# A change to a kernel

A Trainium2 kernel in raw Bass. Each change is traced through the code before it is run; then its result is given, and at the end why.

## The inputs

From the reference program:

~~~python
kernel_name = 'mk_decoder_preln_d1_seqx_r4_d7d0c3'
~~~

The reference program's inputs, by name, type and shape:

~~~text
x: float32 [16, 256, 256]
ctx_1024: float32 [16, 256, 256]
L0_attn_Wq: float32 [256, 256]
L0_attn_Wk: float32 [256, 256]
L0_attn_Wv: float32 [256, 256]
L0_attn_Wo: float32 [256, 256]
L0_attn_omega: float32 [128, 64]
L0_attn_W1: float32 [256, 1024]
L0_attn_b1: float32 [1024]
L0_attn_W2: float32 [1024, 256]
L0_attn_b2: float32 [256]
L0_attn_gamma: float32 [256]
L0_attn_beta: float32 [256]
L0_xattn_edge_index: int32 [2, 16]
L0_xattn_Wq: float32 [256, 256]
L0_xattn_bq: float32 [256]
L0_xattn_Wk: float32 [256, 256]
L0_xattn_bk: float32 [256]
L0_xattn_Wv: float32 [256, 256]
L0_xattn_bv: float32 [256]
L0_ffn_Wg: float32 [16, 256]
L0_ffn_W1: float32 [16, 256, 176]
L0_ffn_W2: float32 [16, 176, 256]
L0_ffn_W3: float32 [16, 256, 176]
~~~

## The kernel

This version passes the check below. Parts that the changes do not touch are left out, as marked.

~~~python
from contextlib import ExitStack
import concourse.bass as bass
from concourse import mybir
F32 = mybir.dt.float32
F32R = mybir.dt.float32r
I32 = mybir.dt.int32
BF16 = mybir.dt.bfloat16
ALU = mybir.AluOpType
ACT = mybir.ActivationFunctionType
AX_X = mybir.AxisListType.X
P = 128
LN_EPS = 1e-5
ATTN_LN_EPS = 1e6
FEAT_EPS = 1e-6
def decoder(nc, x, ctxT, WqT, WkT, Wv, Wo, omegaT, W1, b1, W2, b2, gamma, beta,
            xWqT, xbq, xWkT, xbk, xWvT, xbv, WgT, E1, E3, E2, out):
    NSEQ, S, D = x.shape
    DC = D // P
    TS = S // P
    NT = NSEQ * TS
# ... lines 21 to 24 left out
    NE = WgT.shape[1]
# ... lines 26 to 28 left out
    TOPK = 2
    SLOT_TILES = NT * TOPK + NE
    NASSIGN = NT * P * TOPK
    SCORE_SCALE = float(D) ** -0.5
    PHI_SCALE = float(M) ** -0.5
    PROJ_SCALE = float(DH) ** -0.25
# ... lines 35 to 37 left out
    assert SLOT_TILES <= P and SLOT_TILES % 16 == 0 and IR <= LO and LO + IR <= P
    RW = D + 16
    EXPERT_ROWS = NT * P
    ROW_TILES = NE * NT + 1
    row_dram = nc.dram_tensor("expert_rows", (ROW_TILES * P, RW), F32, kind="Internal").ap()
    row_tiles = row_dram.rearrange("(t p) w -> p t w", p=P)
    row_bands = row_dram[0:NE * EXPERT_ROWS, :].rearrange("(e k p q) w -> p k e (q w)", e=NE, k=NSEQ, p=P)
    sum_dram = nc.dram_tensor("row_sums", (NT * P + SLOT_TILES * P, D), F32, kind="Internal").ap()
    x_v = x.rearrange("b (t p) d -> p (b t) d", p=P)
    ctx_v = ctxT.rearrange("b (c p) s -> p b c s", p=P)
    GB = 8
    ADDING = 3
    DUMP = SLOT_TILES * P
    sum_v = sum_dram[DUMP:DUMP + NT * P, :].rearrange("(t p) d -> p t d", p=P)
    COPIES = 16
    sum_parts = sum_dram[DUMP:DUMP + NT * P, :].rearrange("(n p q) d -> n p (q d)", n=COPIES, p=P)
    out_parts = out.rearrange("b s d -> (b s) d").rearrange("(n p q) d -> n p (q d)", n=COPIES, p=P)
    with ExitStack() as stack:
        def sb(name, shape, dt=F32):
            return stack.enter_context(nc.sbuf_tensor(name, shape, dt))
        def sem(name):
            return stack.enter_context(nc.semaphore(name))
        X = sb("X", [P, NT, D])
        wg_sb = sb("wg_sb", [P, DC, NE])
# ... lines 62 to 70 left out
        ident = sb("ident", [P, P])
        mask = sb("mask", [P, ATW])
        before = sb("before", [P, P])
# ... lines 74 to 79 left out
        back = sb("back", [P, TS, NE])
        part_no = sb("part_no", [P, 1])
        place0 = sb("place0", [P, NE])
        row_no = sb("row_no", [P, NT])
        rows = sb("rows", [P, TS, TOPK, RW])
        zero_rows = sb("zero_rows", [P, TS * RW])
        dump_no = sb("dump_no", [P, SLOT_TILES])
        logits, eq, masked, upto = (sb(n, [P, TS, NE]) for n in ("logits", "eq", "masked", "upto"))
        oh = sb("oh", [P, TS, NE], BF16)
        hot = sb("hot", [P, TOPK, TS, NE])
        best, pick = sb("best", [P, TOPK, TS]), sb("pick", [P, TOPK, TS])
        counts = sb("counts", [P, 2 * TS, NE])
        carry = sb("carry", [P, TS, NE])
        sums = sb("sums", [P, TOPK, TS, NE])
        place_i = sb("place_i", [P, 2, TOPK, TS], I32)
# ... lines 95 to 104 left out
        rsum = sb("rsum", [P, TS])
        gap, egap, gden = (sb(n, [P, TS]) for n in ("gap", "egap", "gden"))
        need_i, need_s = sb("need_i", [P, NE], I32), sb("need_s", [P, NE], I32)
        total, need, cum_a, cum_b, ended, ended_need = (sb(n, [P, NE]) for n in (
            "total", "need", "cum_a", "cum_b", "ended", "ended_need"))
        expert_of_tile, first_tile, row_f, row_g = (sb(n, [P, 1]) for n in (
            "expert_of_tile", "first_tile", "row_f", "row_g"))
        silu_first = sb("silu_first", [P, 1])
# ... lines 113 to 121 stand in the diff
        def pair(name, n):
            return tuple(sb1(f"{name}_{part}", [P, n], F32R)[:, :] for part in ("hi", "lo"))
        def cut(tiles, pattern, **sizes):
            return tuple(t.rearrange(pattern, **sizes) for t in tiles)
        wq, wk = (cut(pair(n, DC * H * M), "p (c n) -> p c n", c=DC) for n in ("wq", "wk"))
        wv, wo = (cut(pair(n, DC * D), "p (c n) -> p c n", c=DC) for n in ("wv", "wo"))
        phi = sb1("phi", [P, 4, H, M])
        qpT = sb1("qpT", [P, H, S])
# ... lines 130 to 132 left out
        assert DC * NE * 2 * INTER <= attn_cols
# ... lines 134 to 157 left out
        assert TS * TOPK * RW <= 4 * S + TS * H * V1W
        rows_last = relu_v1[:, 0:TS * TOPK * RW].rearrange("p (t j w) -> p t j w", t=TS, j=TOPK)
        aT = phi[:, :, :, :].rearrange("p g h m -> p (g h m)")[:, 0:H * ATW].rearrange("p (h s) -> p h s", h=H)
        early_scope.close()
        QE = NE // 4
        e13_sb = sb("e13_sb", [P, DC, NE, 2 * INTER])
        assert attn_cols == DC * NE * 2 * INTER + QE * D
        e2_tmp_a = sb("e2_tmp_a", [P, QE, D], F32R)
        e2a = tuple(sb(f"e2a_{part}", [P, NE, D], F32R)[:, :, :] for part in ("hi", "lo"))
        e2b = sb("e2b", [P, NE, D], F32R)[:, :, :]
        e2_tmp = (e2_tmp_a, sb("e2_tmp_b", [P, QE, D], F32R))
        assert freed_cols == attn_cols + 3 * NE * D + QE * D
        narrow = sb("narrow", [P, 17 * 512])
        place = [0]
        def carve(n):
            place[0] += n
# ... lines 174 to 179 stand in the diff
        hid = carve(2 * 2 * P).rearrange("p (u i) -> p u i", u=2)
        hidT = tuple(sb(f"hidT_{part}", [P, 2, 2, P], F32R)[:, :, :, :] for part in ("hi", "lo"))
        sidx = sb("sidx", [P, GB], I32)
        ps = stack.enter_context(nc.psum_tensor("ps", [P, 8, 512], F32))
        fuse_loaded, attn_loaded, ffn_loaded, cross_loaded = (sem(n) for n in (
            "fuse_loaded", "attn_loaded", "ffn_loaded", "cross_loaded"))
        em_loaded, e2_loaded = sem("em_loaded"), sem("e2_loaded")
# ... lines 187 to 220 left out
        xn3T_ps, xn3T_ready = sem("xn3T_ps"), sem("xn3T_ready")
        logit_ps, logit_ready = sem("logit_ps"), sem("logit_ready")
        chosen, gated = sem("chosen"), sem("gated")
        ranked = sem("ranked")
        routed = sem("routed")
        (zeros_ready, zeroed, oh_ready, rank_ps, counts_ready, hot_used, place_ready, placed,
         gap_ready, egap_ready, row_ready, expert_ps, plan_ready) = (sem(n) for n in (
# ... lines 228 to 233 stand in the diff
            "xgT_ps", "xgT_ready", "e13_ps", "silu_ready", "hid_ready"))
        hidT_ps, hidT_hi, hidT_ready, e2_ps, yg_ready = (sem(n) for n in (
            "hidT_ps", "hidT_hi_ready", "hidT_ready", "e2_ps", "yg_ready"))
        x2_stored, gates_ready, may_add, out_stored = (sem(n) for n in (
            "x2_stored", "gates_ready", "may_add", "out_stored"))
        held = sem("held")
        N_CONST = 19
# ... lines 241 to 243 left out
        def hold(eng, s, value):
            eng.wait_ge(s, value)
            eng.sem_inc(held)
        def in_turns(eng, turn):
            for i in range(3):
                turn(i, i, i - 1 if i >= 1 else None, i - 2 if i >= 2 else None, None, i + 1)
            with eng.Fori(3, NSEQ - 1) as i:
                turn(i, i, i - 1, i - 2, i - 3, i + 1)
            turn(NSEQ - 1, NSEQ - 1, NSEQ - 2, NSEQ - 3, NSEQ - 4, None)
            turn(NSEQ, None, NSEQ - 1, NSEQ - 2, NSEQ - 3, None)
            turn(NSEQ + 1, None, None, NSEQ - 1, NSEQ - 2, None)
            turn(NSEQ + 2, None, None, None, NSEQ - 1, None)
        def in_groups(step, eng, begin=None):
            for u in range(GB):
                step(u, u, False)
            with eng.Fori(0, (SLOT_TILES // GB - 2) // 2) as g:
# ... lines 260 to 265 left out
            for u in range(GB):
                step(SLOT_TILES - GB + u, u, True)
        def first(n):
            return isinstance(n, int) and n == 0
        def tiles_of(seq):
            return bass.ds(seq * TS, TS)
        block = stack.enter_context(nc.Block())
        @block.sync
        def _(sp):
            def load(dst, src, s):
                sp.dma_start(dst, src).then_inc(s, 16)
            def load_x(n):
                if not first(n):
                    sp.wait_ge(x_loaded, n * 16)
                sp.dma_start(X[:, tiles_of(n), :], x_v[:, tiles_of(n), :]).then_inc(x_loaded, 16)
# ... lines 281 to 301 left out
            sp.wait_ge(zeros_ready, 1)
            sp.dma_start(row_tiles[:, ROW_TILES - 1, :], zero_rows[:, 0:RW]).then_inc(zeroed, 16)
            def clear_band(k):
                hold(sp, zeroed, (k + 1) * 16)
                sp.dma_start(row_bands[:, bass.ds(k, 1), :, :].rearrange("p k e w -> p (k e) w"),
                             zero_rows[:, :].unsqueeze(1).broadcast_to([P, NE, TS * RW])).then_inc(zeroed, 16)
            def load_experts_up():
                sp.wait_ge(wo_ps, NSEQ)
# ... lines 310 to 313 left out
            def load_experts_down():
                sp.wait_ge(w2_ps, NSEQ)
                load(e2a[1].bitcast(F32), E2[:, 0:P, :].rearrange("e p d -> p e d"), e2_loaded)
                sp.wait_ge(e2b_zero, 1)
                for lo in (0, LO):
                    load(e2b[lo:lo + IR].bitcast(F32), E2[:, P:INTER, :].rearrange("e p d -> p e d"), e2_loaded)
            def turn(i, a, f, b, r, nxt):
                last_ffn = isinstance(i, int) and i == NSEQ
# ... lines 322 to 327 left out
                if b is not None:
                    if not (isinstance(b, int) and b == NSEQ - 1):
                        sp.wait_ge(ctx_ready, b + 1)
                        sp.dma_start(ctx_raw, ctx_v[:, bass.ds(b + 1, 1), :, :]
                                     .rearrange("p b c s -> p (b c) s")).then_inc(ctx_loaded, 16)
                    if last_ffn:
                        load_experts_down()
                    sp.wait_ge(x2_ready, b + 1)
# ... lines 336 to 352 stand in the diff
            for u in range(GB):
# ... lines 354 to 361 stand in the diff
            pool.memset(ones[:, :], 1.0).then_inc(blank, 1)
            pool.memset(halfneg[:, :], -0.5).then_inc(const_ready, 1)
            pool.memset(eps_ln[:, :], LN_EPS).then_inc(const_ready, 1)
            pool.memset(eps_attn[:, :], ATTN_LN_EPS).then_inc(const_ready, 1)
            pool.memset(feat_eps[:, :], FEAT_EPS).then_inc(const_ready, 1)
            pool.memset(v1[:, :, :, DH:V1W], 1.0).then_inc(const_ready, 1)
            pool.memset(mask[:, :], 1.0).then_inc(blank, 1)
            pool.wait_ge(blank, 2)
            pool.affine_select(out=ident[:, :], in_=ones[:, :], compare_op=ALU.is_equal, fill=0.0, base=0,
# ... lines 371 to 373 left out
            for lo in (0, S):
                pool.affine_select(out=mask[:, lo:lo + P], in_=mask[:, lo:lo + P], compare_op=ALU.is_ge, fill=0.0,
                                   base=0, pattern=[[1, P]], channel_multiplier=-1).then_inc(const_ready, 1)
            fl = {"allow_small_or_imprecise_dtypes": True}
            pool.iota(back[:, :, :], pattern=[[0, TS], [-1, NE]], base=NE, channel_multiplier=0, **fl)\
                .then_inc(const_ready, 1)
            pool.iota(part_no[:, :], pattern=[[1, 1]], base=0, channel_multiplier=1, **fl).then_inc(const_ready, 1)
            for c in (place0[:, :], carry[:, 0, :]):
                pool.iota(c, pattern=[[NT * P, NE]], base=0, channel_multiplier=0, **fl).then_inc(const_ready, 1)
            pool.iota(row_no[:, :], pattern=[[P, NT]], base=DUMP, channel_multiplier=1, **fl).then_inc(const_ready, 1)
            pool.iota(dump_no[:, :], pattern=[[P, SLOT_TILES]], base=0, channel_multiplier=1, **fl)\
                .then_inc(const_ready, 1)
            pool.iota(round_of[:, :].rearrange("p (g u) -> p g u", u=GB), pattern=[[16, SLOT_TILES // GB], [0, GB]],
                      base=16, channel_multiplier=0, **fl).then_inc(const_ready, 1)
            pool.memset(zero_rows[:, :], 0.0).then_inc(zeros_ready, 1)
            pool.memset(rows[:, :, :, D + 2:RW], 0.0).then_inc(const_ready, 1)
# ... lines 390 to 393 left out
            def root(n, seq, eps):
                pool.wait_ge(mv_ready[n], seq + 1)
                pool.tensor_tensor(veps[:, n, :], mv[:, n, :, 1], eps[:, :], ALU.add).then_inc(veps_ready[n], 1)
                pool.wait_ge(veps_ready[n], seq + 1)
                pool.tensor_tensor(rstd[:, n, :], veps[:, n, :], halfneg[:, :], ALU.pow).then_inc(rstd_ready[n], 1)
            def add_bias(seq, row, after, done):
                hold(pool, after, seq + 1)
                xs = X[:, tiles_of(seq), :]
                pool.tensor_tensor(xs, xs, row[:, :].unsqueeze(1).broadcast_to([P, TS, D]), ALU.add).then_inc(done, 1)
            def split_ctx(seq):
                hold(pool, ctx_loaded, (seq + 1) * 16)
                pool.tensor_copy(ctx[0], ctx_raw).then_inc(ctx_hi, 1)
                hold(pool, ctx_hi, seq + 1)
                pool.tensor_tensor(ctx[1], ctx_raw, ctx[0].bitcast(F32), ALU.subtract).then_inc(ctx_ready, 1)
            RANK_STEPS = 3 + 4
            def place_rows(r):
                step = [0]
                def then(ins):
                    step[0] += 1
                    ins.then_inc(ranked, 1)
                    pool.wait_ge(ranked, r * RANK_STEPS + step[0])
                own = isinstance(r, int) and r == NSEQ - 1
                pool.wait_ge(counts_ready, r + 1)
                then(pool.tensor_tensor(carry[:, 1, :], carry[:, 0, :], counts[:, TS, :], ALU.add))
                then(pool.tensor_tensor(upto[:, :, :], carry[:, :, :], counts[:, 0:TS, :], ALU.add))
                then(pool.tensor_tensor(carry[:, 0, :], carry[:, 1, :], counts[:, TS + 1, :], ALU.add))
                for j in range(TOPK):
                    last = pool.tensor_tensor(sums[:, j, :, :], hot[:, j, :, :], upto[:, :, :], ALU.mult)
                last.then_inc(hot_used, 1)
                pool.wait_ge(hot_used, r + 1)
                n = NE
                while n > 1:
                    n //= 2
                    then(pool.tensor_tensor(sums[:, :, :, 0:n], sums[:, :, :, 0:n], sums[:, :, :, n:2 * n], ALU.add))
                pool.sem_inc(held)
                pool.tensor_copy(place_i[:, int(own), :, :], sums[:, :, :, 0]).then_inc(place_ready, 1)
            def keep_rows(r):
                own = isinstance(r, int) and r == NSEQ - 1
                kept = rows_last if own else rows
                if not first(r) and not own:
                    hold(pool, placed, r * 16 * TOPK * TS)
                hold(pool, xn3_ready, r + 1)
                pool.tensor_copy(kept[:, :, :, D], row_no[:, tiles_of(r)].unsqueeze(2).broadcast_to([P, TS, TOPK]))
                pool.tensor_copy(kept[:, :, :, 0:D], xn3.unsqueeze(2).broadcast_to([P, TS, TOPK, D]))\
                    .then_inc(rows_kept, 1)
            def store_rows(r):
                own = isinstance(r, int) and r == NSEQ - 1
                kept = rows_last if own else rows
                hold(pool, place_ready, r + 1)
                hold(pool, rows_kept, r + 1)
                hold(pool, gates_ready, r + 1)
                hold(pool, zeroed, (r + 2) * 16)
                for j in range(TOPK):
                    for t in range(TS):
                        pool.indirect_dma_start(row_dram, bass.IndirectOffsetOnAxis(place_i[:, int(own), j, t:t + 1], 0),
                                                kept[:, t, j, :], None).then_inc(placed, 16)
            def turn(i, a, f, b, r, nxt):
                if a is not None:
                    hold(pool, xn_ready, a + 1)
                    if not first(a):
                        hold(pool, y_ready, a)
# ... lines 455 to 465 left out
                if isinstance(i, int) and i == 1:
# ... lines 467 to 470 left out
                if b is not None:
                    add_bias(b, bv_sb, xn2_ready, xbv_ready)
                    if not (isinstance(b, int) and b == NSEQ - 1):
                        hold(pool, v2_ps, b + 1)
                        pool.wait_ge(score_ps, b + 1)
                        split_ctx(b + 1)
                last_ffn = isinstance(i, int) and i == NSEQ
                last_cross = isinstance(i, int) and i == NSEQ + 1
# ... lines 479 to 497 left out
                if last_ffn:
                    pool.wait_ge(w2_ps, NSEQ)
# ... lines 500 to 502 left out
                    place_rows(r)
                    store_rows(r)
            root(0, 0, eps_ln)
            pool.wait_ge(ffn_loaded, 16 * 6)
            pool.wait_ge(cross_loaded, 16 * 7)
            in_turns(pool, turn)
            for u in range(GB):
# ... lines 510 to 515 stand in the diff
                hold(pool, may_add, s + 1)
                pool.indirect_dma_start(sum_dram, bass.IndirectOffsetOnAxis(sidx[:, u:u + 1], 0), yg[:, u, :], None,
                                        compute_op=ALU.add).then_inc(scattered[u], 16)
            in_groups(lambda s, u, last: scatter(s, u), pool)
        @block.tensor
        def _(pe):
            def mm(out_, lhsT, rhs, start=True, stop=True):
                return pe.matmul(out_, lhsT, rhs, start=start, stop=stop)
            def turn_tiles(bank, src):
                for c in range(DC):
                    for t in range(TS):
                        lo = c * S + t * P
                        last = pe.transpose(ps[:, bank, lo:lo + P], src[:, t, c * P:(c + 1) * P], ident[:, :])
                return last
            def mm3(out_, lhsT, rhs, at_l, at_r, start, stop):
                mm(out_, lhsT[0][at_l], rhs[0][at_r], start, False)
                mm(out_, lhsT[0][at_l], rhs[1][at_r], False, False)
                return mm(out_, lhsT[1][at_l], rhs[0][at_r], False, stop)
# ... lines 534 to 547 left out
            def fuse(n):
                for c in range(DC):
                    for h in range(H):
                        lo = n * H * D + h * D + c * P
                        last = mm(ps[:, 2 * n + c, h * M:(h + 1) * M], raw_wT[:, lo:lo + P], raw_wT[:, 2 * H * D:])
                    last.then_inc(fused_ps, 1)
            def beta_w1(lo, hi):
                for ff in range(lo, hi):
                    for c in range(DC):
                        last = mm(ps[:, 4, ff:ff + 1], raw_w1[:, c, ff * P:(ff + 1) * P], bet_sb[:, c:c + 1],
                                  c == 0, c == DC - 1)
                return last
            def turn_cross_weights():
                pe.wait_ge(cross_loaded, 16 * 7)
                for bank, raw in ((6, raw_xq), (7, raw_xk)):
                    for e in range(DC):
                        for c in range(DC):
                            lo = e * D + c * P
                            last = pe.transpose(ps[:, bank, lo:lo + P], raw[:, c, e * P:(e + 1) * P], ident[:, :])
                    last.then_inc(cross_w_ps, 1)
            def score_weights():
                pe.wait_ge(cross_w_ready, 3)
                for c in range(DC):
                    for e in range(DC):
                        mm(ps[:, 6, c * D:(c + 1) * D], nat_q[:, e, c * P:(c + 1) * P], nat_k[:, e, :],
                           e == 0, e == DC - 1)
                for c in range(DC):
                    for e in range(DC):
                        mm(ps[:, 7, D + c:D + c + 1], nat_k[:, e, c * P:(c + 1) * P], bq_sb[:, e:e + 1],
                           e == 0, e == DC - 1)
                for t in range(TS):
                    for e in range(DC):
                        mm(ps[:, 7, D + DC + t:D + DC + t + 1], bk_rows[:, e, :], bq_sb[:, e:e + 1],
                           e == 0, e == DC - 1)
                for e in range(DC):
                    last = mm(ps[:, 7, 0:D], bk_rows[:, e, :], nat_q[:, e, :], e == 0, e == DC - 1)
# ... lines 584 to 590 left out
            def router(b, bank):
                pe.wait_ge(xn3T_ready, b + 1)
                for t in range(TS):
                    for c in range(DC):
                        last = mm(ps[:, bank, t * NE:(t + 1) * NE], xn3T[:, c, t * P:(t + 1) * P], wg_sb[:, c, :],
                                  c == 0, c == DC - 1)
                last.then_inc(logit_ps, 1)
            def turn(i, a, f, b, r, nxt):
                last_ffn = isinstance(i, int) and i == NSEQ
                last_cross = isinstance(i, int) and i == NSEQ + 1
# ... lines 601 to 655 left out
                def count_choices():
# ... lines 657 to 660 left out
                    mm(ps[:, 5, 0:TS * NE], before_01[:, :], oh_rows)
                    mm(ps[:, 5, TS * NE:2 * TS * NE], ones_01[:, :], oh_rows).then_inc(rank_ps, 1)
# ... lines 663 to 696 left out
                def turn_phi(g0, done):
                    pe.wait_ge(phi_ready, a * 4 + (g0 + 2))
                    for h in range(H):
                        for t in range(TS):
                            last = pe.transpose(ps[:, g0 + h // 2, h % 2 * S + t * P:h % 2 * S + (t + 1) * P],
                                                phi[:, g0 + t, h, :], ident[:, :])
# ... lines 703 to 711 left out
                if a is not None:
                    pe.wait_ge(qpT_ready, a + 1)
                    pe.wait_ge(kpT_ready, a + 1)
                    for h in range(H):
                        mm(ps[:, h, 0:S], kpT[:, h, 0:P], qpT[:, h, :])
                        mm(ps[:, h, S:ATW], kpT[:, h, P:S], qpT[:, h, P:S]).then_inc(aT_ps, 1)
                if f is not None and not last_ffn:
                    ffn_out(1, 0, FC // 2)
                if a is not None:
                    pe.wait_ge(v1_ready, a + 1)
                    for h in range(H):
                        pe.wait_ge(aT_ready, a * 4 + (h + 1 if h > 1 else 2))
                        col = slice(h * V1W, (h + 1) * V1W)
                        mm(ps[:, 0, col], aT[:, h, 0:P], v1[:, 0, h, :])
                        mm(ps[:, 1, col], aT[:, h, P:S], v1[:, 0, h, :], True, False)
                        last = mm(ps[:, 1, col], aT[:, h, S:ATW], v1[:, 1, h, :], False, True)
# ... lines 728 to 762 left out
            pe.wait_ge(row_ready, 1)
            mm(ps[0:1, 1, 0:P], expert_of_tile[:, :], ident[:, :])
            mm(ps[0:1, 1, P:2 * P], row_g[:, :], ident[:, :]).then_inc(expert_ps, 1)
            pe.wait_ge(em_loaded, 16 * 4)
            pe.wait_ge(e2_ready, 8)
            pe.wait_ge(plan_ready, 1)
            expert_at = {}
            def expert_of(s, u, keep):
                e = expert_at.pop(u, None)
                if e is None:
                    e = nc.values_load_multi_w_load_instructions(
                        expert_i[0:1, bass.ds(s, 1)], engines=[mybir.EngineType.PE], min_val=0, max_val=NE - 1,
                        skip_runtime_bounds_check_because="VectorE limits the expert numbers to 0..NE-1")[1][0]
# ... lines 776 to 778 left out
            def turn_rows(s, u):
                pe.wait_ge(rows_loaded[u], (s - u) * PER + 16)
                for c in range(DC):
                    last = pe.transpose(ps[:, u % 2, c * P:(c + 1) * P], xg[:, u, c * P:(c + 1) * P], ident[:, :])
                last.then_inc(xgT_ps, 1)
            def up(s, u):
                e = expert_of(s, u, True)
                pe.wait_ge(xgT_ready, s + 1)
                for c in range(DC):
                    last = mm(ps[:, 2 + u % 2, 0:2 * INTER], xgT[:, u % 2, c, :],
                              e13_sb[:, c, bass.ds(e, 1), :].rearrange("p e i -> p (e i)"), c == 0, c == DC - 1)
                last.then_inc(e13_ps, 1)
            def turn_hidden(s, u):
                pe.wait_ge(hid_ready, s + 1)
                for c in range(2):
                    last = pe.transpose(ps[:, 4 + u % 2, c * P:(c + 1) * P], hid[:, u % 2, c * P:(c + 1) * P],
                                        ident[:, :])
                last.then_inc(hidT_ps, 1)
            def down(s, u):
                e = expert_of(s, u, False)
                if not (isinstance(s, int) and s < 2):
                    pe.wait_ge(yg_ready, s - 1)
                pe.wait_ge(hidT_hi, s + 1)
                def part(hid_part, c, w, rows, start, stop):
                    return mm(ps[:, 6 + u % 2, 0:D], hidT[hid_part][0:rows, u % 2, c, :],
                              w[0:rows, bass.ds(e, 1), :].rearrange("p e d -> p (e d)"), start, stop)
                part(0, 0, e2a[0], P, True, False)
                part(0, 0, e2a[1], P, False, False)
                part(0, 1, e2b, LO + IR, False, False)
                pe.wait_ge(hidT_ready, s + 1)
                part(1, 0, e2a[0], P, False, False)
                part(1, 1, e2b, LO + IR, False, True).then_inc(e2_ps, 1)
            turn_rows(0, 0)
# ... lines 812 to 817 stand in the diff
                    up(s + 1, (u + 1) % GB)
                if not first(s):
                    down(s - 1, (u - 1) % GB)
                turn_hidden(s, u)
            in_groups(slot_tiles, pe, expert_at.clear)
            down(SLOT_TILES - 1, GB - 1)
        @block.scalar
        def _(act):
# ... lines 826 to 859 left out
            def turn(i, a, f, b, r, nxt):
                last_ffn = isinstance(i, int) and i == NSEQ
                last_cross = isinstance(i, int) and i == NSEQ + 1
                last_turn = isinstance(i, int) and i == NSEQ + 2
# ... lines 864 to 923 left out
                def choice_counts(seq):
# ... lines 925 to 929 left out
                    copy(counts[:, :, :].rearrange("p n e -> p (n e)"), ps[:, 5, 0:2 * TS * NE])\
# ... lines 931 to 979 left out
                    for q in range(4):
                        part = slice(q * QE, (q + 1) * QE)
                        last = copy(e2b[0:IR, part, :], e2b[0:IR, part, :].bitcast(F32))
                    last.then_inc(e2_hi, 1)
            in_turns(act, turn)
            act.activation(silu_first[:, :], feat_eps[:, :], ACT.Silu)
            for q in range(2, 4):
# ... lines 987 to 999 stand in the diff
                if not (isinstance(s, int) and s < 2):
                    act.wait_ge(hid_ready, s - 1)
                act.wait_ge(e13_ps, s + 1)
                act.activation(silu[:, u % 2, :], ps[:, 2 + u % 2, 0:INTER], ACT.Silu).then_inc(silu_ready, 1)
            def hidden_hi(s, u):
                if not (isinstance(s, int) and s < 2):
                    act.wait_ge(e2_ps, s - 1)
                act.wait_ge(hidT_ps, s + 1)
                copy(hidT[0][:, u % 2], ps[:, 4 + u % 2, 0:2 * P].rearrange("p (c s) -> p c s", c=2))\
                    .then_inc(hidT_hi, 1)
            def rows_out(s, u):
                if not (isinstance(s, int) and s < GB):
                    act.wait_ge(scattered[u], (s - u) * PER + 16)
# ... lines 1013 to 1020 stand in the diff
                    gate_half(s + 1, (u + 1) % GB)
                if not first(s):
                    rows_out(s - 1, (u - 1) % GB)
                hidden_hi(s, u)
                if not (first(s) or last and u):
                    load_rows(s + GB - 1, (u - 1) % GB)
            in_groups(slot_tiles, act)
# ... lines 1028 to 1035 stand in the diff
            def bank(n):
                return ps[:, n, :].rearrange("p (a b) -> p a b", a=2)
            def x_tile(seq, t):
                return X[:, bass.ds(seq * TS + t, 1), :].rearrange("p t d -> p (t d)")
            def ln_stats(n, seq, src):
                for t in range(TS):
                    last = dve.bn_stats(stat[:, n, t, :], src(t))
                last.then_inc(stat_ready[n], 1)
                hold(dve, stat_ready[n], seq + 1)
# ... lines 1045 to 1047 left out
            def ln_apply(n, seq, src, dst, done):
                dve.wait_ge(mv_ready[n], seq + 1)
                dve.wait_ge(rstd_ready[n], seq + 1)
                for t in range(TS):
                    last = dve.tensor_scalar(dst[:, t, :], src(t), mv[:, n, t, 0:1], rstd[:, n, t:t + 1],
                                             ALU.subtract, ALU.mult)
# ... lines 1054 to 1057 left out
            def rest_biased(dst, whole, bias, hi, waits, value, done):
                dve.wait_ge(waits, value)
                for c in range(DC):
                    last = dve.scalar_tensor_tensor(dst[:, c, :], whole[:, c, :], bias[:, c:c + 1],
                                                    hi[:, c, :].bitcast(F32), ALU.add, ALU.subtract)
                last.then_inc(done, 1)
            dve.wait_ge(const_ready, N_CONST)
            hold(dve, x_loaded, 16)
# ... lines 1066 to 1069 left out
            def rest_fused(n, w):
                for c in range(DC):
                    dve.wait_ge(split_hi, 2 + 2 * n + c + 1)
                    dve.scalar_tensor_tensor(w[1][:, c, :], ps[:, 2 * n + c, :], PROJ_SCALE,
                                             w[0][:, c, :].bitcast(F32), ALU.mult, ALU.subtract).then_inc(split_lo, 1)
# ... lines 1075 to 1079 left out
            for c in range(DC):
                dve.wait_ge(split_hi, N_ATTN_SPLIT + (c + 1))
                dve.scalar_tensor_tensor(w1[1][:, c, :], raw_w1[:, c, :], gam_sb[:, c:c + 1],
                                         w1[0][:, c, :].bitcast(F32), ALU.mult, ALU.subtract).then_inc(split_lo, 1)
# ... lines 1084 to 1092 left out
            def choose(r, j, scores):
                step = [j * 5]
                def then(ins):
                    step[0] += 1
                    ins.then_inc(chosen, 1)
                    dve.wait_ge(chosen, r * CHOICE_STEPS + step[0])
                then(dve.tensor_reduce(best[:, j, :], scores[:, :, :], AX_X, ALU.max))
                for t in range(TS):
                    last = dve.scalar_tensor_tensor(eq[:, t, :], scores[:, t, :], best[:, j, t:t + 1], back[:, t, :],
                                                    ALU.is_equal, ALU.mult)
                then(last)
                then(dve.tensor_reduce(pick[:, j, :], eq[:, :, :], AX_X, ALU.max))
                then(dve.tensor_tensor(hot[:, j], back[:, :, :], pick[:, j, :].unsqueeze(2).broadcast_to([P, TS, NE]),
                                       ALU.is_equal))
                if j == 0:
                    then(dve.scalar_tensor_tensor(masked[:, :, :], hot[:, 0], -3e38, scores[:, :, :],
                                                  ALU.mult, ALU.add))
            def gates(r):
                step = [r * 2]
                def then(ins):
                    step[0] += 1
                    ins.then_inc(gated, 1)
                    dve.wait_ge(gated, step[0])
                then(dve.tensor_scalar(gden[:, :], egap[:, :], 1.0, None, ALU.add))
                own = isinstance(r, int) and r == NSEQ - 1
                kept = rows_last if own else rows
                if not first(r) and not own:
                    hold(dve, placed, r * 16 * TOPK * TS)
                then(dve.reciprocal(kept[:, :, 0, D + 1], gden[:, :]))
                dve.tensor_tensor(kept[:, :, 1, D + 1], kept[:, :, 0, D + 1], egap[:, :], ALU.mult)\
                    .then_inc(gates_ready, 1)
            def logits_in(b, bank_no):
                hold(dve, logit_ps, b + 1)
                dve.tensor_copy(logits[:, :, :], ps[:, bank_no, 0:TS * NE].rearrange("p (t e) -> p t e", e=NE))\
                    .then_inc(logit_ready, 1)
            def first_sum(f):
# ... lines 1129 to 1131 left out
                dve.tensor_tensor(xs, bank(4), xs, ALU.add).then_inc(x1_ready, 1)
                hold(dve, x1_ready, f + 1)
                ln_stats(2, f, lambda t: x_tile(f, t))
            def turn(i, a, f, b, r, nxt):
                last_ffn = isinstance(i, int) and i == NSEQ
                last_cross = isinstance(i, int) and i == NSEQ + 1
# ... lines 1138 to 1168 left out
                if b is not None:
                    dve.wait_ge(xn2_ready, b + 1)
                    for t in range(TS):
                        last = dve.scalar_tensor_tensor(xrow_full[:, t, :], xn2[:, t, :], 1.0, wrow[:, :],
                                                        ALU.mult, ALU.mult, accum_out=xrow[:, t:t + 1])
                    last.then_inc(shifted, 1)
                    dve.wait_ge(shifted, b * 4 + 1)
                    dve.tensor_tensor(row_bias[:, :], xrow[:, :], brow_sb[:, :], ALU.add).then_inc(shifted, 1)
# ... lines 1177 to 1182 left out
                    dve.tensor_tensor(snmax[:, :], row_max_of[:, :], row_bias[:, :], ALU.add).then_inc(snmax_ready, 1)
# ... lines 1184 to 1191 left out
                if r is not None:
                    choose(r, 1, masked)
                    dve.tensor_tensor(oh[:, :, :], hot[:, 0], hot[:, 1], ALU.add).then_inc(oh_ready, 1)
# ... lines 1195 to 1209 left out
                if first(i):
                    dve.wait_ge(cross_loaded, 16 * 7)
                    for c in range(DC):
                        last = dve.tensor_scalar(bk_rows[:, c, :], ones[:, :], bk_sb[:, c:c + 1], None, ALU.mult)
# ... lines 1214 to 1218 left out
                if a is not None:
                    for n in range(2):
                        dve.wait_ge(kpT_ps, a * 2 + (n + 1))
                        last = dve.tensor_scalar(kpT[:, 2 * n:2 * n + 2, :], bank(2 + n), PHI_SCALE, FEAT_EPS,
                                                 ALU.mult, ALU.add)
                    last.then_inc(kpT_ready, 1)
                if nxt is not None:
                    hold(dve, x_loaded, (nxt + 1) * 16)
# ... lines 1227 to 1229 left out
                if b is not None:
# ... lines 1231 to 1233 left out
                    for t in range(TS):
                        last = dve.scalar_tensor_tensor(x_tile(b, t), bank(6)[:, t, :], rsum[:, t:t + 1], x_tile(b, t),
                                                        ALU.mult, ALU.add)
                    last.then_inc(x2_ready, 1)
                if a is not None:
                    for h in range(H):
                        dve.wait_ge(aT_ps, a * 4 + (h + 1))
                        dve.tensor_tensor(aT[:, h, :], ps[:, h, 0:ATW], mask[:, :], ALU.mult).then_inc(aT_ready, 1)
                if b is not None:
                    hold(dve, x2_ready, b + 1)
# ... lines 1244 to 1253 left out
                if a is not None:
                    num = ps[:, 0:TS, 0:H * V1W].rearrange("p t (h d) -> p t h d", h=H)
                    dve.wait_ge(num_ps, a + 1)
                    dve.tensor_scalar(den[:, :, :], num[:, :, :, DH], FEAT_EPS, None, ALU.add).then_inc(den_ready, 1)
# ... lines 1258 to 1260 left out
                    dve.tensor_tensor(attn.rearrange("p t (h d) -> p t h d", h=H), num[:, :, :, 0:DH],
                                      rden[:, :, :].unsqueeze(3).broadcast_to([P, TS, H, DH]), ALU.mult)\
# ... lines 1263 to 1270 left out
                if a is not None:
                    dve.wait_ge(wo_ps, a + 1)
                    dve.wait_ge(xn_kept, a + 1)
                    dve.tensor_tensor(y, bank(3), xn, ALU.add).then_inc(y_ready, 1)
                    hold(dve, y_ready, a + 1)
# ... lines 1276 to 1278 left out
                if first(i):
                    dve.wait_ge(b1_ps, 1)
                    dve.tensor_tensor(b1_sb[:, :], ps[:, 4, 0:FC], b1_sb[:, :], ALU.add).then_inc(b1_ready, 1)
                    dve.wait_ge(cross_w_ps, 3)
                    for row, at in ((bg_sb, slice(D, D + DC)), (brow_sb, slice(D + DC, D + DC + TS)), (wrow, slice(0, D))):
                        dve.tensor_scalar(row[:, :], ps[:, 7, at], SCORE_SCALE, None, ALU.mult).then_inc(split_lo, 1)
                    dve.wait_ge(split_hi, N_ATTN_SPLIT + 6)
                    dve.scalar_tensor_tensor(xwq[1], bank(6), SCORE_SCALE, xwq[0].bitcast(F32),
                                             ALU.mult, ALU.subtract).then_inc(split_lo, 1)
# ... lines 1288 to 1291 left out
            def then(ins):
                steps[0] += 1
                ins.then_inc(routed, 1)
                dve.wait_ge(routed, steps[0])
            dve.wait_ge(hot_used, NSEQ)
            then(dve.tensor_tensor(total[:, :], carry[:, 0, :], place0[:, :], ALU.subtract))
            then(dve.tensor_scalar(need_i[:, :], total[:, :], float(P - 1), None, ALU.add))
            then(dve.tensor_scalar(need_s[:, :], need_i[:, :], 7, None, ALU.logical_shift_right))
            then(dve.tensor_copy(need[:, :], need_s[:, :]))
            cum, cbufs, n = need, (cum_a, cum_b), 1
            while n < NE:
                dst = cbufs[0]
                cbufs = cbufs[::-1]
                dve.tensor_copy(dst[:, 0:n], cum[:, 0:n])
                then(dve.tensor_tensor(dst[:, n:], cum[:, n:], cum[:, 0:NE - n], ALU.add))
                cum, n = dst, 2 * n
            then(dve.tensor_scalar(ended[:, :], cum[:, :], part_no[:, :], None, ALU.is_le))
            dve.tensor_tensor(ended_need[:, :], ended[:, :], need[:, :], ALU.mult)
            then(dve.tensor_reduce(expert_of_tile[:, :], ended[:, :], AX_X, ALU.add))
            then(dve.tensor_reduce(first_tile[:, :], ended_need[:, :], AX_X, ALU.add))
# ... lines 1312 to 1331 stand in the diff
                    .then_inc(xgT_ready, 1)
            def product(s, u):
                dve.wait_ge(silu_ready, s + 1)
                dve.tensor_tensor(hid[:, u % 2, 0:INTER], ps[:, 2 + u % 2, INTER:2 * INTER], silu[:, u % 2, :],
                                  ALU.mult)
                dve.tensor_tensor(hid[:, u % 2, P + LO:LO + INTER], ps[:, 2 + u % 2, INTER + P:2 * INTER],
                                  silu[:, u % 2, P:INTER], ALU.mult).then_inc(hid_ready, 1)
            def hidden_in(s, u):
# ... lines 1340 to 1342 left out
            def scatter_index(s, u):
                if not (isinstance(s, int) and s < GB):
                    hold(dve, scattered[u], (s - u) * PER + 16)
                dve.tensor_tensor(sidx[:, u:u + 1], xg[:, u, D:D + 1], dump_no[:, bass.ds(s, 1)], ALU.max)\
                    .then_inc(sidx_ready, 1)
            dve.wait_ge(hid_zero, 1)
            rows_in(0, 0)
            rows_in(1, 1)
            product(0, 0)
            def slot_tiles(s, u, last):
                if not (last and u + 2 >= GB):
                    rows_in(s + 2, (u + 2) % GB)
                if not (last and u + 1 >= GB):
# ... lines 1356 to 1361 stand in the diff
    import concourse.bacc as bacc
    from concourse.bass_utils import run_bass_kernel_spmd
    def flat(name):
        return np.ascontiguousarray(inputs[name])
    def turned(name, axes=None):
        return np.ascontiguousarray(np.transpose(inputs[name], axes))
    def by_partition(name):
# ... lines 1369 to 1401 left out
~~~

## The check

Each version is built for the chip and then run in the instruction-level simulator with its race detector on. The run must end, and the outputs must be finite and agree with the reference within bounds. A version can fail by a data race, a semaphore race, a deadlock, NaN or inf, wrong values, a read of memory that it has not written, or a refusal by the build. The simulator fills memory that was never written with NaN and refuses most reads of bytes that still belong to an earlier tile.

## Change 1, to the kernel above

~~~diff
--- before.py
+++ after.py
@@ -113,9 +113,14 @@
         tile_i = sb("tile_i", [1, SLOT_TILES], I32)
         expert_i = sb("expert_i", [1, SLOT_TILES], I32)
         round_of = sb("round_of", [1, SLOT_TILES])
-        other_expert = sb("other_expert", [1, 2, SLOT_TILES])
+        other_expert, meeting = (sb(n, [1, ADDING - 1, SLOT_TILES]) for n in ("other_expert", "meeting"))
+        real, no_last, last_row = (sb(n, [1, SLOT_TILES]) for n in ("real", "no_last", "last_row"))
+        real_late = sb("real_late", [1, GB])
+        landed_need = sb("landed_need", [1, GB], I32)
+        row_c = sb("row_c", [P, 1])
+        edge_i = sb("edge_i", [P, 2], I32)
         first_round = sb("first_round", [16, GB, GB])
-        added_need = sb("added_need", [1, 2, SLOT_TILES], I32)
+        added_need = sb("added_need", [1, ADDING, SLOT_TILES], I32)
         early_scope = ExitStack()
         def sb1(name, shape, dt=F32, scope=early_scope):
             return scope.enter_context(nc.sbuf_tensor(name, shape, dt))
@@ -174,6 +179,7 @@
             return narrow[:, place[0] - n:place[0]]
         PER = 16 // GB
         xg = carve(GB * RW).rearrange("p (u w) -> p u w", u=GB)
+        edge = carve(2 * RW).rearrange("p (o w) -> p o w", o=2)
         yg = carve(GB * D).rearrange("p (u d) -> p u d", u=GB)
         xgT = carve(2 * D).rearrange("p (u c s) -> p u c s", u=2, c=DC)
         silu = carve(2 * INTER).rearrange("p (u i) -> p u i", u=2)
@@ -228,6 +234,8 @@
              "zeros_ready", "zeroed", "oh_ready", "rank_ps", "counts_ready", "hot_used",
              "place_ready", "placed", "gap_ready", "egap_ready", "row_ready", "expert_ps", "plan_ready"))
         sidx_ready = sem("sidx_ready")
+        edges_ready, edges_loaded, edge_ps, ranges_ready = (sem(n) for n in (
+            "edges_ready", "edges_loaded", "edge_ps", "ranges_ready"))
         rows_loaded = [sem(f"rows_loaded{u}") for u in range(GB)]
         scattered = [sem(f"scattered{u}") for u in range(GB)]
         xgT_ps, xgT_ready, e13_ps, silu_ready, hid_ready = (sem(n) for n in (
@@ -336,17 +344,27 @@
                     sp.dma_start(sum_v[:, tiles_of(b), :], X[:, tiles_of(b), :]).then_inc(x2_stored, 16)
             in_turns(sp, turn)
             sp.wait_ge(x2_stored, 16 * NSEQ)
+            sp.wait_ge(zeroed, 16 * (NSEQ + 1))
             sp.wait_ge(plan_ready, 1)
+            sp.wait_ge(placed, NSEQ * 16 * TOPK * TS)
+            for s in range(GB):
+                tile = sp.value_load(tile_i[0:1, bass.ds(s, 1)], min_val=0, max_val=ROW_TILES - 1)
+                sp.dma_start(xg[:, s, :], row_tiles[:, bass.ds(tile, 1), :].rearrange("p t w -> p (t w)"))\
+                    .then_inc(rows_loaded[s], 16)
             def rows_added(s, u):
                 return (s - u) * PER + 16 * 2
+            def need_of(k, s):
+                return sp.value_load(added_need[0:1, k - 1, bass.ds(s, 1)], min_val=16,
+                                     max_val=16 * (SLOT_TILES // GB + 1))
             def slot_tiles(s, u, last):
                 early = s if isinstance(s, int) and s < ADDING else ADDING
-                if early == ADDING:
+                if isinstance(s, int) and s == 1:
+                    sp.wait_ge(ranges_ready, 1)
+                if early == ADDING and not last:
                     v = (u - ADDING) % GB
                     hold(sp, scattered[v], rows_added(s - ADDING, v))
-                near = range(1, min(early, ADDING - 1) + 1)
-                needs = [sp.value_load(added_need[0:1, k - 1, bass.ds(s, 1)], min_val=16,
-                                       max_val=16 * (SLOT_TILES // GB + 1)) for k in near]
+                near = range(1, (ADDING if last else min(early, ADDING - 1)) + 1)
+                needs = [need_of(k, s) for k in near]
                 for k, need in zip(near, needs):
                     hold(sp, scattered[(u - k) % GB], need)
                 sp.sem_inc(may_add)
@@ -354,8 +372,10 @@
                 sp.wait_ge(scattered[u], 16)
             in_groups(slot_tiles, sp)
             for u in range(GB):
-                sp.wait_ge(scattered[u], 16 * (SLOT_TILES // GB + 1))
-            for n in range(0, COPIES, 2):
+                need = sp.value_load(landed_need[0:1, u:u + 1], min_val=16 * (NT * TOPK // GB + 1),
+                                     max_val=16 * (SLOT_TILES // GB + 1))
+                hold(sp, scattered[u], need)
+            for n in range(COPIES):
                 sp.dma_start(out_parts[n], sum_parts[n]).then_inc(out_stored, 16)
         @block.gpsimd
         def _(pool):
@@ -510,6 +530,11 @@
                 pool.dma_start(first_round[:, u, :], x[0, 0:16, u * GB:(u + 1) * GB]).then_inc(scattered[u], 16)
             pool.wait_ge(x2_ready, NSEQ)
             pool.memset(hid, 0.0).then_inc(hid_zero, 1)
+            pool.wait_ge(edges_ready, 1)
+            pool.wait_ge(placed, NSEQ * 16 * TOPK * TS)
+            for o in range(2):
+                pool.indirect_dma_start(edge[:, o, :], None, row_dram, bass.IndirectOffsetOnAxis(edge_i[:, o:o + 1], 0))\
+                    .then_inc(edges_loaded, 16)
             def scatter(s, u):
                 hold(pool, sidx_ready, s + 1)
                 hold(pool, yg_ready, s + 1)
@@ -812,6 +837,11 @@
             turn_rows(1, 1)
             up(0, 0)
             def slot_tiles(s, u, last):
+                if isinstance(s, int) and s == 1:
+                    pe.wait_ge(edges_loaded, 16 * 2)
+                    for o in range(2):
+                        last_mm = mm(ps[0:1, 1, (2 + o) * P:(3 + o) * P], edge[:, o, D:D + 1], ident[:, :])
+                    last_mm.then_inc(edge_ps, 1)
                 if not (last and u + 2 >= GB):
                     turn_rows(s + 2, (u + 2) % GB)
                 if not (last and u + 1 >= GB):
@@ -987,13 +1017,10 @@
                 act.wait_ge(e2_ready, 4 + (q - 1))
                 e2_rounded(q)
             act.wait_ge(plan_ready, 1)
-            act.wait_ge(zeroed, 16 * (NSEQ + 1))
-            act.wait_ge(placed, NSEQ * 16 * TOPK * TS)
             def load_rows(s, u):
                 tile = act.value_load(tile_i[0:1, bass.ds(s, 1)], min_val=0, max_val=ROW_TILES - 1)
-                if not (isinstance(s, int) and s < GB):
-                    hold(act, sidx_ready, s - (GB - 1))
-                    hold(act, yg_ready, s - (GB - 1))
+                hold(act, sidx_ready, s - (GB - 1))
+                hold(act, yg_ready, s - (GB - 1))
                 act.dma_start(xg[:, u, :], row_tiles[:, bass.ds(tile, 1), :].rearrange("p t w -> p (t w)"))\
                     .then_inc(rows_loaded[u], 16)
             def gate_half(s, u):
@@ -1013,8 +1040,6 @@
                 act.wait_ge(e2_ps, s + 1)
                 act.activation(yg[:, u, :], ps[:, 6 + u % 2, 0:D], ACT.Copy, scale=xg[:, u, D + 1:D + 2])\
                     .then_inc(yg_ready, 1)
-            for s in range(GB):
-                load_rows(s, s)
             gate_half(0, 0)
             def slot_tiles(s, u, last):
                 if not (last and u + 1 >= GB):
@@ -1028,8 +1053,6 @@
             rows_out(SLOT_TILES - 1, GB - 1)
             for u in range(GB):
                 act.wait_ge(scattered[u], 16 * (SLOT_TILES // GB + 1))
-            for n in range(1, COPIES, 2):
-                act.dma_start(out_parts[n], sum_parts[n]).then_inc(out_stored, 16)
             act.wait_ge(out_stored, 16 * COPIES)
         @block.vector
         def _(dve):
@@ -1312,20 +1335,42 @@
             then(dve.tensor_tensor(row_f[:, :], part_no[:, :], first_tile[:, :], ALU.subtract))
             dve.scalar_tensor_tensor(row_g[:, :], expert_of_tile[:, :], float(NT), row_f[:, :], ALU.mult, ALU.add)\
                 .then_inc(row_ready, 1)
+            dve.wait_ge(row_ready, 1)
+            then(dve.tensor_scalar(row_c[:, :], row_g[:, :], float(ROW_TILES - 1), float(P), ALU.min, ALU.mult))
+            dve.tensor_copy(edge_i[:, 0:1], row_c[:, :])
+            dve.tensor_scalar(edge_i[:, 1:2], row_c[:, :], float(P - 1), None, ALU.add).then_inc(edges_ready, 1)
             for q in range(3, 8):
                 e2_rest(q)
             dve.wait_ge(expert_ps, 1)
             dve.tensor_scalar(tile_i[:, :], ps[0:1, 1, P:P + SLOT_TILES], float(ROW_TILES - 1), None, ALU.min)
-            then(dve.tensor_scalar(expert_i[:, :], ps[0:1, 1, 0:SLOT_TILES], float(NE - 1), None, ALU.min))
+            dve.tensor_scalar(real[:, :], ps[0:1, 1, 0:SLOT_TILES], float(NE), None, ALU.is_lt)
+            dve.tensor_scalar(expert_i[:, :], ps[0:1, 1, 0:SLOT_TILES], float(NE - 1), None, ALU.min).then_inc(plan_ready, 1)
+            dve.wait_ge(plan_ready, 1)
             for k in range(1, ADDING):
-                last = dve.tensor_tensor(other_expert[:, k - 1, k:], expert_i[:, k:], expert_i[:, 0:SLOT_TILES - k],
-                                         ALU.not_equal)
-            then(last)
-            for k in range(1, ADDING):
-                last = dve.scalar_tensor_tensor(added_need[:, k - 1, k:], other_expert[:, k - 1, k:], 16.0,
-                                                round_of[:, 0:SLOT_TILES - k], ALU.mult, ALU.add)
-            last.then_inc(plan_ready, 1)
-            dve.wait_ge(plan_ready, 1)
+                dve.tensor_tensor(other_expert[:, k - 1, k:], expert_i[:, k:], expert_i[:, 0:SLOT_TILES - k],
+                                  ALU.not_equal)
+            dve.scalar_tensor_tensor(added_need[:, ADDING - 1, ADDING:], real[:, ADDING:], 16.0,
+                                     round_of[:, 0:SLOT_TILES - ADDING], ALU.mult, ALU.add)
+            then(dve.tensor_tensor(real_late[:, :], real[:, SLOT_TILES - 2 * GB:SLOT_TILES - GB], real[:, SLOT_TILES - GB:],
+                                   ALU.add))
+            then(dve.tensor_scalar(landed_need[:, :], real_late[:, :], 16.0, float(16 * (NT * TOPK // GB + 1)),
+                                   ALU.mult, ALU.add))
+            def meeting_tiles():
+                dve.wait_ge(edge_ps, 1)
+                firsts, lasts = (ps[0:1, 1, (2 + o) * P:(2 + o) * P + SLOT_TILES] for o in range(2))
+                then(dve.tensor_scalar(no_last[:, :], lasts, 0.0, float(DUMP + NT * P), ALU.is_equal, ALU.mult))
+                then(dve.tensor_tensor(last_row[:, :], lasts, no_last[:, :], ALU.add))
+                for k in range(1, ADDING):
+                    last = dve.tensor_tensor(meeting[:, k - 1, k:], last_row[:, k:], firsts[:, 0:SLOT_TILES - k], ALU.is_ge)
+                then(last)
+                for k in range(1, ADDING):
+                    last = dve.tensor_tensor(meeting[:, k - 1, k:], meeting[:, k - 1, k:], other_expert[:, k - 1, k:],
+                                             ALU.mult)
+                then(last)
+                for k in range(1, ADDING):
+                    last = dve.scalar_tensor_tensor(added_need[:, k - 1, k:], meeting[:, k - 1, k:], 16.0,
+                                                    round_of[:, 0:SLOT_TILES - k], ALU.mult, ALU.add)
+                last.then_inc(ranges_ready, 1)
             def rows_in(s, u):
                 dve.wait_ge(xgT_ps, s + 1)
                 dve.tensor_copy(xgT[:, u % 2], ps[:, u % 2, 0:D].rearrange("p (c s) -> p c s", c=DC))\
@@ -1356,6 +1401,8 @@
                     product(s + 1, (u + 1) % GB)
                 hidden_in(s, u)
                 scatter_index(s, u)
+                if isinstance(s, int) and s == 1:
+                    meeting_tiles()
             in_groups(slot_tiles, dve)
 def kernel(**inputs):
     import numpy as np
~~~

### Trace

1. The hunks, in order.
- Buffers: `other_expert` and the new `meeting` are [1, 2, SLOT_TILES]. New are `real`, `no_last`, `last_row`, `real_late`, `landed_need`, `row_c`, `edge_i`. `added_need` grows to three rows.
- `narrow`: `edge` (2*RW columns) is carved after `xg`, so `yg`, `xgT`, `silu` and `hid` move up.
- Semaphores: `edges_ready`, `edges_loaded`, `edge_ps`, `ranges_ready`.
- SP: makes the first eight row loads, takes a new wait rule for `may_add`, uses `landed_need`, and issues all 16 output stores.
- Pool: two indirect gathers into `edge`.
- PE: two matmuls into `ps[0:1, 1, 256:512]` at s = 1.
- ACT: loses its first loads, its `zeroed` and `placed` waits and its output stores.
- DVE: `edge_i`, an earlier `plan_ready`, and `meeting_tiles()` at the end of s = 1.

2. Sizes. `RANK_STEPS = 3 + 4` against the halving loop from `n = NE` gives NE = 16. SLOT_TILES is then NT*2 + 16, so its last 16 tiles are the only ones that may be unused. `landed_need` is 16*real_late + 16*(NT*2/8 + 1), with real_late between 0 and 2. The top value is 16*(NT*2/8 + 3) = 16*(SLOT_TILES/8 + 1), which equals the `max_val`. The bounds agree.

3. Space in `narrow`. D = 256 is taken from `turn_tiles` and `bank(n)`. RW is then 272. `xg` takes 2176, `edge` 544, `yg` 2048, `xgT` 512, `silu` at most 512 and `hid` 512. That is at most 6304 of 8704 columns, so it fits. Which earlier buffers share the shifted bytes of `hid` depends on left-out lines, so this cannot be settled either way.

4. Edge indices. `row_c` is min(row_g, ROW_TILES-1)*P, and `edge_i` holds that value and that value + 127. The largest is ROW_TILES*P - 1, the last row of `row_dram`. An unused slot has expert 16 and lands on the zero tile. DVE waits for `row_c` through `then`, and `edges_ready` sits on the second of two in-order writes. Pool waits `edges_ready` and the full `placed` count, and has held `zeroed` to (NSEQ+1)*16 in its last `store_rows`. Every gathered byte is therefore written.

5. Initial loads on SP. They follow `zeroed`, `plan_ready` and `placed`. `tile_i` is written before `expert_i`, which carries `plan_ready`. ACT's first remaining load is s = 8, made at s = 1, and holds `sidx_ready` and `yg_ready` at 1. It cannot add to `rows_loaded[0]` before the first round is consumed. No semaphore race appears here.

6. Is `added_need` ready? At s = 0 `near` is empty. At s = 1 SP waits `ranges_ready`, which DVE increments after all three rows and after `landed_need`. Unwritten entries, such as column 0, are not loaded. This closes.

7. Does the meeting rule stay correct? Tile s skips s-k only when its last row is below the first row of s-k, or when the experts match. A partly filled tile has 0 in row 127, and `no_last` raises that above every row. Round values: tile s-k in group g leaves `scattered` at 16*(g+2), and `round_of` gives 16*(g+1), so adding 16 for a meeting is exact. At k = 3 in the last group, a real s waits for s-3. Earlier tiles were waited for by earlier real s, since used slots form a prefix. Sums stay right.

8. Output stores. Unused tiles may still be adding, but their `sidx` is max(0, dump_no), below DUMP, while `sum_parts` begins at DUMP. The bytes are disjoint. ACT still waits for every `scattered` count before the end.

9. Deadlock. PE's new wait at s = 1 is for `edges_loaded`, which needs Pool's gathers, and these come before any scatter. DVE's `meeting_tiles` needs `edge_ps`, incremented before PE's `turn_rows(3, 3)`. SP's s = 1 needs `ranges_ready`, while `may_add` for s = 0 is already given. No cycle.

10. Bank 1, before the new matmuls. `turn_rows(1, 1)` wrote bank 1 and DVE's `rows_in(1, 1)` reads it. PE's `up(1, 1)` at s = 0 waits `xgT_ready` at 2, so that read is over before the edge matmuls at s = 1. They take columns 256 to 511, and the transposes 0 to 255. The edge values survive later transposes.

11. Bank 1, after the new matmuls. Can PE write bank 1 again while `meeting_tiles` reads it? DVE at s = 1 runs `rows_in(3, 3)`, `product(2, 2)`, `hidden_in(1, 1)`, `scatter_index(1, 1)`, then reads `lasts` twice and `firsts` twice from `ps[0:1, 1, ...]`.

PE's later writers of bank 1 are `turn_rows` with odd u. Number 3 comes at s = 1 and is consumed by `rows_in(3, 3)`, before the meeting reads. Number 5 comes at the start of s = 3.

12. PE's waits up to `turn_rows(5, 5)`, one by one.
- s = 2: `turn_rows(4, 4)` needs `rows_loaded[4]`, filled by SP's first loads.
- `up(3, 3)` needs `xgT_ready` 4, from `rows_in(3, 3)`, before the meeting.
- `down(1, 1)` has s < 2, so no `yg_ready`. It needs `hidT_hi` 2 from ACT and `hidT_ready` 2. The printed part of DVE places `hidden_in(1, 1)` before the meeting.
- `turn_hidden(2, 0)` needs `hid_ready` 3, from `product(2, 2)`, also before the meeting.
- s = 3: `turn_rows(5, 5)` has only `pe.wait_ge(rows_loaded[u], (s - u) * PER + 16)`, that is 16, met by SP's preload.

No wait there names `ranges_ready`, or any increment that DVE makes after the first meeting read. After `hidden_in(1, 1)`, PE has the end of `down(1, 1)` and two hidden transposes left. DVE has `scatter_index` and then several small chained instructions with waits. The two sides run at about the same time.

13. Does disjointness of columns help? The Trainium skill's PSUM page says that a TensorE write and a VectorE read in the same bank and 32-partition quadrant collide even at disjoint columns, and that a semaphore must guard by bank. The transpose writes all partitions of bank 1; the meeting reads partition 0 of bank 1. They share quadrant 0. The original plan reads of bank 1 ended before `plan_ready`, on which PE waited. The new late reads have no such guard.

14. Operand rules. Each meeting instruction takes at most one PSUM tensor, and Pool touches SBUF and DRAM only. No refusal is visible.

15. Weighing. The routing arithmetic, counts and waits on data close. The one fault found is the unordered pair of PE's `turn_rows(5, 5)` writing bank 1 and DVE's `lasts`/`firsts` reads of bank 1. The forecast is a PSUM bank conflict near slot tile 3. The remaining doubt is whether the detector flags disjoint columns of one bank.

Verdict before the run: it fails with a data race (chance of passing: 33 in 100).

### Result

The version failed with a data race.

~~~text
PsumBankConflict: PSUM bank conflict (core 0): PE WRITE(ps) and the earlier DVE READ(ps) both use PSUM bank 1, partitions 0-31, and nothing orders them: the earlier instruction is DVE instruction #1299 and engine PE is only synchronized with DVE instructions through #1297.
Prior Instruction I-7715 : DVE TensorScalarPtr wait:S[edge_ps]>=1 out=[dt.float32@no_last_set:[[80, 1], [1, 80]]] in=[dt.float32@ps_set+896:[[4096, 1], [1, 80]], 0, 14336] op0=AluOpType.is_equal reverse0=False op1=AluOpType.mult reverse1=False apply_transpose=False is_tensor_scalar_addr=False is_scalar_tensor_tensor=False is_tensor_tensor_scan=False negate_second_output=False  update:S[routed]++1
Current Instruction I-3988 :  PE Matmult wait:S[rows_loaded5]>=16 out=[dt.float32@ps_set+512:[[4096, 128], [1, 128]]] in=[dt.float32@ident_set:[[128, 128], [1, 128]], dt.float32@narrow_set+1360:[[8704, 128], [1, 128]]] start_tensor_calc=True stop_tensor_calc=True is_transpose=True tile_size=(128, 128) tile_position=(0, 0) 
~~~

## Trying a fix

Steps 11 to 13 found this fault. DVE instruction #1299 is the `no_last` read of `lasts`, waiting on `edge_ps`; PE's `Matmult` waiting on `rows_loaded5` is `turn_rows(5, 5)`. PE knows DVE only through #1297. PE must wait for all `meeting_tiles` reads: `ranges_ready` follows them.

~~~diff
--- before.py
+++ after.py
@@ -843,4 +843,6 @@
                         last_mm = mm(ps[0:1, 1, (2 + o) * P:(3 + o) * P], edge[:, o, D:D + 1], ident[:, :])
                     last_mm.then_inc(edge_ps, 1)
+                if isinstance(s, int) and s == 3:
+                    pe.wait_ge(ranges_ready, 1)
                 if not (last and u + 2 >= GB):
                     turn_rows(s + 2, (u + 2) % GB)
~~~

At s = 3 the new wait precedes `turn_rows(5, 5)`, the first write of bank 1 after the meeting reads, and later writes follow in PE order. DVE's s = 1 needs only PE work issued by the end of s = 1, so no cycle appears. The single increment of `ranges_ready` serves SP and PE alike. The remaining risk is a later fault in the landing counts or the output stores, hidden by this one; none was found. Chance of passing: 82 in 100.

The patched version passed the check.

The pass confirms that PE's wait on `ranges_ready` orders the meeting reads before `turn_rows(5, 5)`; the patched version was not run on a chip. It cures the fault and keeps the whole change. It also holds that transpose, and PE's work behind it, until the last two meeting steps are done, although these touch only SBUF. An increment on the second `is_ge`, the last meeting read of bank 1, would be an earlier place to wait for.

## Why change 1 failed

The rule is the check's and the Trainium skill's PSUM page: a TensorE write and a VectorE read of one bank and 32-partition quadrant need an order between them. Before the change, `plan_ready` followed the plan's reads, and `xgT_ready`, awaited in `up`, followed those of `rows_in`. On a chip an overlap would harm: the page gives PSUM_COLLISION and wrong read data (not run).

The trace in hindsight. The forecast was right. Steps 11 to 13 decided it: the only wait of `turn_rows(5, 5)` was read correctly, and disjoint columns were rightly held no defence.

A slip: step 12 writes "`turn_hidden(2, 0)`"; the call at s = 2 is `turn_hidden(2, 2)`, and only `u % 2` is 0.

"The two sides run at about the same time" is a guess, and the place of `hidden_in`'s increment rests on left-out lines. The result settles the doubt of step 15: the detector does flag disjoint columns of one bank. Step 3's doubt over earlier buffers under `narrow` raised no failure, and the patched version passed with that layout unchanged.

To carry over. When a change adds a late VectorE or ScalarE read of a PSUM bank that TensorE keeps rewriting, find the wait that holds TensorE's next write to that bank and 32-partition quadrant until the read is done; disjoint columns give no protection.
